# A change to a kernel

A Trainium2 kernel in raw Bass. Each change is traced through the code before it is run; then its result is given, and at the end why.

## The inputs

From the reference program:

~~~python
kernel_name = 'mk_adaln_ffn_d1_seqx_r4_e369a4'
~~~

The reference program's inputs, by name, type and shape:

~~~text
x: float32 [4, 512, 512]
itok_B_0_3: int32 [4]
L0_cond_W_base: float32 [512, 512]
L0_cond_Wt: float32 [512, 512]
L0_cond_A: float32 [4, 16, 512]
L0_cond_B_w: float32 [4, 512, 16]
L0_cond_Wp: float32 [512, 512]
L0_cond_scaling: float32 [4]
L0_ffn_gate_w: float32 [16, 512]
L0_ffn_w_gate: float32 [16, 352, 512]
L0_ffn_w_up: float32 [16, 352, 512]
L0_ffn_w_down: float32 [16, 512, 352]
~~~

## The kernel

This version passes the check below. Parts that the changes do not touch are left out, as marked.

~~~python
# ... lines 1 to 4 stand in the diff
F32 = mybir.dt.float32
F32R = mybir.dt.float32r
BF16 = mybir.dt.bfloat16
I32 = mybir.dt.int32
U32 = mybir.dt.uint32
ALU = mybir.AluOpType
ACT = mybir.ActivationFunctionType
AX_X = mybir.AxisListType.X
NBATCH, SEQ, H = 4, 512, 512
NADAPT, RANK = 4, 16
NEXP, INTER, TOPK = 16, 352, 2
NTOK = NBATCH * SEQ
KH = H // P
RR = NADAPT * RANK
CH = NTOK // P
CPB = CH // NBATCH
NSEL = CH * TOPK
KI = -(-INTER // P)
ILAST = INTER - (KI - 1) * P
NTILE = (NTOK * TOPK + NEXP * (P - 1)) // P
NFULL = NTOK * TOPK // P
TQ = 48
GU = 2 * INTER
# ... lines 28 to 36 stand in the diff
    with ExitStack() as ctx:
        sem_names = []
        def sem(name):
            sem_names.append(name)
            return ctx.enter_context(nc.semaphore(name))
        arena0 = -(-nc.sbuf_base // 64) * 64
        arena_size = nc.sbuf_usable_end // 64 * 64 - arena0
        def region(start, size):
            at = [start]
            def place(name, shape, dt):
                nbytes = 2 if dt == BF16 else 4
                for s in shape[1:]:
                    nbytes *= s
                nbytes = -(-nbytes // 32) * 32
                assert at[0] + nbytes <= start + size, (name, at[0] + nbytes - start - size)
                t = nc.alloc_sbuf_tensor_at(name, shape, dt, offset=arena0 + at[0])
                at[0] += nbytes
                return t
            return place
        SLOT = EW * 4
        o_hi, o_lo, o_raw = 0, NSPLIT * SLOT, 2 * NSPLIT * SLOT
        o_b = o_raw + NRAW * SLOT
        B_SIZE = 36864
        o_c = o_b + B_SIZE
        C_SIZE = arena_size - o_c
        weights = region(0, o_b)
        w_hi = weights("w_hi", [P, NSPLIT * EW], F32R)
# ... lines 64 to 104 stand in the diff
        xg = [r_e(f"xg{i}", [P, H], F32) for i in range(NXG)]
        xt_hi = [r_e(f"xt_hi{i}", [P, H], F32R) for i in range(2)]
        xt_lo = [r_e(f"xt_lo{i}", [P, H], F32R) for i in range(2)]
        sg = [r_e(f"sg{i}", [P, INTER], F32) for i in range(2)]
# ... lines 109 to 111 left out
        ys = [r_e(f"ys{i}", [P, H], F32) for i in range(NYS)]
        r_c = region(o_c, C_SIZE)
        we_hi = [r_c(f"we_hi{i}", [P, KH, H], F32R) for i in range(2)]
        we_lo = [r_c(f"we_lo{i}", [P, KH, H], F32R) for i in range(2)]
        cs = r_c("cs", [P, CW], F32)
# ... lines 117 to 131 stand in the diff
            sem("d_" + n) for n in ("cst", "rc", "small", "wt", "wpt", "wb", "wbt", "adp", "scl")]
# ... lines 133 to 153 stand in the diff
        m_xt, m_gu, m_ht, m_dn = sem("m_xt"), sem("m_gu"), sem("m_ht"), sem("m_dn")
        a_xt, v_xt, a_sg, v_h, a_ht, v_ht, a_ys = [
            sem(n) for n in ("a_xt", "v_xt", "a_sg", "v_h", "a_ht", "v_ht", "a_ys")]
        blk = ctx.enter_context(nc.Block())
        @contextmanager
        def in_use(eng, count, t):
            if t < NFULL:
                yield
            else:
                with eng.If(count > t):
                    yield
        def tile_value(eng, row, t, hi):
            return eng.value_load(tabs[0:1, row, t:t + 1], min_val=0, max_val=hi)
# ... lines 167 to 216 stand in the diff
                e.dma_start(dst, src).then_inc(s, 16)
            load(small_sb[:], small, d_small)
            load(wt_sb[:], wt, d_wt)
            load(wpt_sb[:], wpt, d_wpt)
            load(scl_sb[:], scl, d_scl)
# ... lines 222 to 246 stand in the diff
                for i, (a, b) in enumerate(pairs):
                    mm = e.matmul(dst, a, b, start=first and i == 0, stop=last and i == len(pairs) - 1)
# ... lines 249 to 299 stand in the diff
                    e.matmul(dst, hi, wlo, start=False, stop=False)
                    mm = e.matmul(dst, lo, whi, start=False, stop=k == KH - 1)
                mm.then_inc(m_y, 1)
            def ranks():
# ... lines 304 to 312 stand in the diff
                mm.then_inc(m_rk, 1)
            def slot_tables():
                e.wait_ge(v_ohm, 1)
                e.wait_ge(p_ohq, 1)
                for j in range(NSEL):
                    mm = e.matmul(bank[4][:, 0:2 * TQ], oh_m[:, j], oh_q[:, j].rearrange("p a n -> p (a n)"),
                                  start=j == 0, stop=j == NSEL - 1)
                mm.then_inc(m_tb, 1)
            for c in range(CH):
# ... lines 322 to 332 stand in the diff
                with in_use(e, count, t):
                    e.wait_ge(d_g[t % NXG], 16 * (t // NXG + 1))
                    if t >= 1:
                        e.wait_ge(v_xt, t)
                    for k in range(KH):
                        mm = e.transpose(bank[0][:, k * P:(k + 1) * P], xg[t % NXG][:, k * P:(k + 1) * P], ident)
                    mm.then_inc(m_xt, 1)
            def h_turn(t):
                with in_use(e, count, t):
# ... lines 342 to 346 left out
                    for k in range(KI):
                        w = P if k < KI - 1 else ILAST
                        mm = e.transpose(bank[1][0:w, k * P:(k + 1) * P], hh[t % 2][:, k * P:k * P + w], ident)
                    mm.then_inc(m_ht, 1)
            def gate_up(t):
                with in_use(e, count, t):
# ... lines 353 to 359 stand in the diff
                        hi, lo = (v[t % 2][:, k * P:(k + 1) * P] for v in (xt_hi, xt_lo))
                        for a, w, last in ((hi, w_hi, False), (hi, w_lo, False), (lo, w_hi, True)):
                            for s in range(2):
                                mm = e.matmul(bank[2 + 2 * s + t % 2][:, 0:INTER], a,
                                              w[:, bass.ds(at + (k * GU + s * INTER), INTER)],
                                              start=k == 0 and a is hi and w is w_hi,
                                              stop=k == KH - 1 and last)
                    mm.then_inc(m_gu, 1)
            def down(t):
                with in_use(e, count, t):
# ... lines 370 to 376 stand in the diff
                        n = P if k < KI - 1 else ILAST
                        hi, lo = (v[t % 2][0:n, k * P:(k + 1) * P] for v in (ht_hi, ht_lo))
                        for a, w, last in ((hi, w_hi, False), (hi, w_lo, False), (lo, w_hi, True)):
                            mm = e.matmul(bank[6 + t % 2][:], a, w[0:n, bass.ds(at + (GUW + k * H), H)],
                                          start=k == 0 and a is hi and w is w_hi, stop=k == KI - 1 and last)
                    mm.then_inc(m_dn, 1)
            x_turn(0)
            for t in range(NTILE + 1):
# ... lines 385 to 388 left out
                if t < NTILE:
                    gate_up(t)
                if t >= 1:
                    down(t - 1)
# ... lines 393 to 406 stand in the diff
                    e.wait_ge(v_ws, n + 1)
                    if b >= 2 and i == 0:
                        e.wait_ge(m_y, CPB * (b - 1))
                    e.activation(we_hi[b % 2][:, i], wsum[n % 2][:], ACT.Copy).then_inc(a_whi, 1)
            def y_stage(c):
                e.wait_ge(m_y, c + 1)
                if c >= 2:
# ... lines 414 to 438 stand in the diff
                    if t >= 2:
                        e.wait_ge(m_gu, t - 1)
                    e.activation(xt_hi[t % 2][:], bank[0][:], ACT.Copy).then_inc(a_xt, 1)
            def h_evac(t):
                with in_use(e, count, t):
                    e.wait_ge(m_ht, t + 1)
                    if t >= 2:
                        e.wait_ge(m_dn, t - 1)
                    e.activation(ht_hi[t % 2][:], bank[1][:, 0:KI * P], ACT.Copy).then_inc(a_ht, 1)
            def silu(t):
                with in_use(e, count, t):
                    e.wait_ge(m_gu, t + 1)
                    if t >= 2:
                        e.wait_ge(v_h, t - 1)
                    e.activation(sg[t % 2][:], bank[2 + t % 2][:, 0:INTER], ACT.Silu).then_inc(a_sg, 1)
            def y_weighted(t):
                with in_use(e, count, t):
                    if t == 0:
                        e.wait_ge(v_w, 1)
                    e.wait_ge(m_dn, t + 1)
                    if t >= NYS:
# ... lines 460 to 480 stand in the diff
            def step(ins):
                done[0] += 1
                ins.then_inc(v_chain, 1)
                e.wait_ge(v_chain, done[0])
            def over_e(v):
                return v.unsqueeze(2).to_broadcast([P, CH, NEXP])
            def over_c(v):
                return v.unsqueeze(1).to_broadcast([P, CH, NEXP])
            e.wait_ge(d_cst, 16)
# ... lines 490 to 509 stand in the diff
                    if n == 0:
                        e.wait_ge(d_wbt, 16)
                    e.wait_ge(m_we, n + 1)
                    if n >= 2:
# ... lines 514 to 519 stand in the diff
            done[0] += 2
# ... lines 521 to 528 stand in the diff
            step(e.scalar_tensor_tensor(t1[:], sh[:], 0.0, rev, ALU.is_ge, ALU.mult))
            step(e.tensor_reduce(r1[:], t1[:], AX_X, ALU.max))
            step(e.tensor_tensor(oh1[:], rev, over_e(r1[:]), ALU.is_equal))
            step(e.scalar_tensor_tensor(sh2[:], oh1[:], -3.0e38, sh[:], ALU.mult, ALU.add))
            step(e.tensor_reduce(m2[:], sh2[:], AX_X, ALU.max))
# ... lines 534 to 537 left out
            e.tensor_tensor(chosen[:], oh1[:], oh2[:], ALU.add).then_inc(v_cho, 1)
            e.wait_ge(a_exp, 1)
# ... lines 540 to 544 left out
            step(e.reciprocal(cA[:], sm[:]))
            step(e.tensor_tensor(e1[:], e1[:], cA[:], ALU.mult))
            step(e.tensor_tensor(e2[:], e2[:], cA[:], ALU.mult))
            step(e.scalar_tensor_tensor(den[:], e1[:], 1e-20, e2[:], ALU.add, ALU.add))
# ... lines 549 to 555 stand in the diff
            thr = rc[:, R_THR:R_THR + 16].unsqueeze(1).to_broadcast([P, NEXP, 16])
            step(e.tensor_tensor(t1[:], cnt.unsqueeze(2).to_broadcast([P, NEXP, 16]), thr, ALU.is_gt))
            step(e.tensor_reduce(ntile, t1[:], AX_X, ALU.add))
            cum = rc[:, R_CUM:R_CUM + 256].rearrange("p (a n) -> p a n", n=NEXP)
            step(e.tensor_tensor(t1[:], ntile.unsqueeze(1).to_broadcast([P, NEXP, NEXP]), cum, ALU.mult))
# ... lines 561 to 567 stand in the diff
                step(e.tensor_tensor(t1[:], oh[:], rank[:], ALU.mult))
                step(e.tensor_reduce(slot[:, k * CH:(k + 1) * CH], t1[:], AX_X, ALU.add))
            step(e.tensor_copy(slot_i[:], slot))
            step(e.tensor_single_scalar(part_i[:], slot_i[:], P - 1, ALU.bitwise_and))
            step(e.tensor_copy(place_f[:], part_i[:]))
            step(e.tensor_single_scalar(part_i[:], slot_i[:], 7, ALU.arith_shift_right))
# ... lines 574 to 594 stand in the diff
            step(e.tensor_tensor(t3, rf[:, 0].unsqueeze(2).to_broadcast([1, TQ, 5]),
# ... lines 596 to 618 stand in the diff
            def h_low(t):
                with in_use(e, count, t):
                    e.wait_ge(a_ht, t + 1)
                    e.tensor_tensor(ht_lo[t % 2][:], bank[1][:, 0:KI * P], ht_hi[t % 2][:], ALU.subtract).then_inc(v_ht, 1)
            def product(t):
                with in_use(e, count, t):
                    e.wait_ge(a_sg, t + 1)
# ... lines 626 to 658 stand in the diff
                e.tensor_tensor(oh_q[:, k * CH:(k + 1) * CH, 1], oh_q[:, k * CH:(k + 1) * CH, 0],
                                w[:].unsqueeze(2).to_broadcast([P, CH, TQ]), ALU.mult).then_inc(p_chain, 1)
            e.wait_ge(p_chain, TOPK)
            tok = cs[:, C_TOK:C_TOK + CH].unsqueeze(2).to_broadcast([P, CH, TQ])
            for k in range(TOPK):
# ... lines 664 to 670 stand in the diff
            for i in range(2):
                e.wait_ge(d_y[i], 16 * (CH // 2))
            e.wait_ge(d_out, 16)
            def gather(t):
# ... lines 675 to 680 left out
            def scatter(t):
                with in_use(e, count, t):
# ... lines 683 to 685 left out
                    e.indirect_dma_start(out=out, out_offset=bass.IndirectOffsetOnAxis(ap=sidx[:, t:t + 1], axis=0),
                                         in_=ys[t % NYS][:], in_offset=None, bounds_check=NTOK - 1,
                                         oob_is_err=False, compute_op=ALU.add).then_inc(d_s, 16)
# ... lines 689 to 696 left out
def kernel(**inputs):
# ... lines 698 to 700 left out
    get = {k: np.asarray(v) for k, v in inputs.items()}
    def chunks(a):
        return a.reshape(KH, P, -1).transpose(1, 0, 2)
    cst = np.zeros((P, CW), np.float32)
# ... lines 705 to 711 stand in the diff
    rcst[:, R_REV:R_REV + NEXP] = NEXP - np.arange(NEXP)
    rcst[:, R_THR:R_THR + 16] = P * np.arange(16)
    rcst[:, R_CUM:R_CUM + 256] = np.tril(np.ones((NEXP, NEXP))).reshape(-1)
    rcst[:, R_IM:R_IM + P] = np.arange(P)
    rcst[:, R_TH3:R_TH3 + 5] = NSPLIT * np.arange(1, 6)
    x = get["x"]
# ... lines 718 to 727 stand in the diff
    dn[:, :INTER] = get["L0_ffn_w_down"].transpose(0, 2, 1)
    dn = dn.reshape(NEXP, KI, P, H).transpose(0, 2, 1, 3).reshape(NEXP, P, DW)
    arrays = {
        "cst": cst, "rcst": rcst, "small": small, "adp": adp, "scl": scl,
# ... lines 732 to 742 left out
~~~

## The check

Each version is built for the chip and then run in the instruction-level simulator with its race detector on. The run must end, and the outputs must be finite and agree with the reference within bounds. A version can fail by a data race, a semaphore race, a deadlock, NaN or inf, wrong values, a read of memory that it has not written, or a refusal by the build. The simulator fills memory that was never written with NaN and refuses most reads of bytes that still belong to an earlier tile. The race detector takes semaphore waits and drains, with what follows from them, as order. Queue order serves between TensorE's matmuls and transposes, except in the row-tile case below; on another engine it does not order a compute instruction's write after an earlier compute instruction's read, whatever the distance. It also counts as data races, when nothing orders them, two engines on one PSUM bank and 32-partition quadrant, reads included; two matmuls from different row tiles of one tiling mode into one bank and quadrant; and two Pool instructions in which different Q7 cores both read or both write the same 16 partitions, the cores being counted from each operand's start partition. A wait on an engine's compute instruction covers its earlier compute instructions. Most reads of SBUF or PSUM bytes last written under another tensor's name are refused, padding included.

## Change 1, to the kernel above

~~~diff
--- before.py
+++ after.py
@@ -1,4 +1,4 @@
-from contextlib import ExitStack, contextmanager
+from contextlib import ExitStack, contextmanager, nullcontext
 import concourse.bass as bass
 from concourse import mybir
 P = 128
@@ -28,9 +28,12 @@
 GUW = KH * GU
 DW = KI * H
 EW = GUW + DW
+WIDE = 5 * NEXP
 NRAW, NSPLIT = 2, 3
+C_LOAD = 9
 NXG, NYS = 4, 3
 SKIP = 4096
+SM = 3 * P
 C_ID, C_IQ, C_TOK, C_ADP, CW = 0, P, P + TQ, P + TQ + CH, P + TQ + CH + 1
 R_TRI, R_ONE, R_REV, R_THR, R_CUM, R_TH3, R_IM, RW = 0, P, 2 * P, 2 * P + 16, 2 * P + 32, 2 * P + 288, 2 * P + 293, 3 * P + 293
 def build(nc, cst, rcst, small, adp, scl, wt, wpt, wb, wbt, xt, x, wall, out):
@@ -64,41 +67,47 @@
         w_lo = weights("w_lo", [P, NSPLIT * EW], F32R)
         w_raw = weights("w_raw", [P, NRAW * EW], F32)
         r_hi0 = region(o_hi, SLOT)
-        oh_m = r_hi0("oh_m", [P, NSEL, P], F32)
+        x_st = [r_hi0(f"x_st{i}", [P, KH, SEQ], F32) for i in range(2)]
+        mqg = r_hi0("mqg", [RR, 2, NBATCH, NEXP], F32)
+        oh_m = region(o_hi, SLOT)("oh_m", [P, NSEL, P], F32)
         r_hi12 = region(o_hi + SLOT, 2 * SLOT)
-        x_raw = r_hi12("x_raw", [P, NBATCH, KH, SEQ], F32)
+        x_hi = r_hi12("x_hi", [P, NBATCH, KH, SEQ], F32R)
         wsum = [r_hi12("wsum0", [P, H], F32)]
         r_lo0 = region(o_lo, SLOT)
         oh_q = r_lo0("oh_q", [P, NSEL, 2, TQ], F32)
-        g_sb = r_lo0("g_sb", [P, KH, RR], F32)
-        mqg = r_lo0("mqg", [RR, NBATCH, NEXP], F32)
         tok_f, emp_f = [r_lo0(n, [P, TQ], F32) for n in ("tok_f", "emp_f")]
+        small_sb = region(o_lo, SLOT)("small_sb", [P, KH, SM], F32)
         r_lo12 = region(o_lo + SLOT, 2 * SLOT)
-        x_hi = [r_lo12(f"x_hi{i}", [P, KH, SEQ], F32R) for i in range(2)]
-        x_lo = [r_lo12(f"x_lo{i}", [P, KH, SEQ], F32R) for i in range(2)]
+        x_lo = r_lo12("x_lo", [P, NBATCH, KH, SEQ], F32R)
         wsum.append(r_lo12("wsum1", [P, H], F32))
         r_raw0 = region(o_raw, SLOT)
         rc = r_raw0("rc", [P, RW], F32)
         tri = r_raw0("tri", [P, P], BF16)
         ones = r_raw0("ones", [P, P], BF16)
-        rt = [r_raw0(f"rt{i}", [P, CH, NEXP], F32) for i in range(7)]
-        chosen = r_raw0("chosen", [P, CH, NEXP], BF16)
-        cc = [r_raw0(f"cc{i}", [P, CH], F32) for i in range(12)]
-        slot_f, place_f, tile_f = [r_raw0(n, [P, NSEL], F32) for n in ("slot_f", "place_f", "tile_f")]
-        slot_i, part_i = [r_raw0(n, [P, NSEL], I32) for n in ("slot_i", "part_i")]
-        trows = [r_raw0(f"trow{i}", [1, 1, TQ], F32) for i in range(3)]
-        run_i = r_raw0("run_i", [1, TQ], I32)
-        t_row = r_raw0("t_row", [P, TQ, NEXP], F32)
+        r_g = region(o_raw + 4096, SLOT - 4096)
+        gt_sb = r_g("gt_sb", [P, H], F32)
+        g_hi, g_lo = [r_g(n, [P, KH, P], F32R) for n in ("g_hi", "g_lo")]
+        lt_sb = [r_g(f"lt_sb{i}", [NEXP, SEQ], F32) for i in range(2)]
+        r_t = region(o_raw + 4096, SLOT - 4096)
+        rt = [r_t(f"rt{i}", [P, CH, NEXP], F32) for i in range(7)]
+        chosen = r_t("chosen", [P, CH, NEXP], BF16)
+        cc = [r_t(f"cc{i}", [P, CH], F32) for i in range(12)]
+        slot_f, place_f, tile_f = [r_t(n, [P, NSEL], F32) for n in ("slot_f", "place_f", "tile_f")]
+        slot_i, part_i = [r_t(n, [P, NSEL], I32) for n in ("slot_i", "part_i")]
+        t_row = r_t("t_row", [1, TQ, NEXP], F32)
+        trows = [r_t(f"trow{i}", [1, 1, TQ], F32) for i in range(3)]
+        run_i = r_t("run_i", [1, TQ], I32)
         r_raw1 = region(o_raw + SLOT, SLOT)
         wt_sb = r_raw1("wt_sb", [P, KH, H], F32)
         wpt_sb = r_raw1("wpt_sb", [P, KH, H], F32)
         r_b = region(o_b, B_SIZE)
         wbt_sb = r_b("wbt_sb", [P, KH, H], F32)
         wb_sb = r_b("wb_sb", [P, KH, H], F32)
-        mqt = r_b("mqt", [RR, NBATCH, H], F32)
+        mq_hi = [r_b(f"mq_hi{i}", [P, H], F32R) for i in range(2)]
+        mq_lo = [r_b(f"mq_lo{i}", [P, H], F32R) for i in range(2)]
+        p_st = r_b("p_st", [P, H], F32R)
         p_sb = r_b("p_sb", [RR, H], F32)
-        qt_sb = r_b("qt_sb", [RR, H], F32)
-        small_sb = r_b("small_sb", [P, KH, 3 * RR], F32)
+        qt_sb = r_b("qt_sb", [P, H], F32)
         q_sb = r_b("q_sb", [P, KH, RR], F32)
         y_st = [r_b(f"y_st{i}", [P, H], F32) for i in range(2)]
         r_e = region(o_b, B_SIZE)
@@ -117,15 +126,15 @@
         wtab = r_c("wtab", [P, TQ], F32)
         gidx = r_c("gidx", [P, TQ], U32)
         sidx = r_c("sidx", [P, TQ], U32)
-        tabs = r_c("tabs", [1, 5, TQ], I32)
-        mask = r_c("mask", [RR, NBATCH], F32)
-        adp_sb = r_c("adp_sb", [RR, NBATCH], I32)
-        scl_sb = r_c("scl_sb", [RR, 1], F32)
-        T_EXP, T_RAW, T_SPL, T_NEW, T_CNT = range(5)
+        T_RUN, T_RAW, T_SPL, T_NEW, T_CNT, T_REX, NTAB = range(7)
+        tabs = r_c("tabs", [1, NTAB, TQ], I32)
+        mask = r_c("mask", [P, NBATCH], F32)
+        adp_sb = r_c("adp_sb", [P, NBATCH], I32)
+        scl_sb = r_c("scl_sb", [P, 1], F32)
         ident = cs[:, C_ID:C_ID + P]
-        at_s = small_sb[:, :, 0:RR]
-        bw_s = small_sb[:, :, RR:2 * RR]
-        gt_s = small_sb[:, :, 2 * RR:3 * RR]
+        at_s = small_sb[:, :, 0:P]
+        bw_s = small_sb[:, :, P:2 * P]
+        gt_s = small_sb[:, :, 2 * P:3 * P]
         bank = [ctx.enter_context(nc.psum_tensor(f"bank{i}", [P, 512], F32)) for i in range(8)]
         y_dram = nc.dram_tensor("y_rows", [NTOK, H], F32, kind="Internal").ap()
         d_cst, d_rc, d_small, d_wt, d_wpt, d_wb, d_wbt, d_adp, d_scl = [
@@ -133,21 +142,22 @@
         d_x = [sem(f"d_x{b}") for b in range(NBATCH)]
         d_out = sem("d_out")
         d_y = [sem(f"d_y{i}") for i in range(2)]
-        m_p, m_qt, m_q, m_qg, m_g, m_lg, m_rk, m_tb = [
-            sem("m_" + n) for n in ("p", "qt", "q", "qg", "g", "lg", "rk", "tb")]
+        m_p, m_qt, m_q, m_qg, m_g, m_gt, m_lt, m_lg, m_rk, m_tb = [
+            sem("m_" + n) for n in ("p", "qt", "q", "qg", "g", "gt", "lt", "lg", "rk", "tb")]
         m_we = sem("m_we")
         m_y = sem("m_y")
-        a_p, a_qt, a_exp = sem("a_p"), sem("a_qt"), sem("a_exp")
-        a_xhi, p_xlo = sem("a_xhi"), sem("p_xlo")
+        a_p, a_qt, a_g, a_ghi, a_lt, a_exp = [sem("a_" + n) for n in ("p", "qt", "g", "ghi", "lt", "exp")]
+        a_xhi, v_xlo = sem("a_xhi"), sem("v_xlo")
         v_ws, a_whi, p_wlo = sem("v_ws"), sem("a_whi"), sem("p_wlo")
         a_y = sem("a_y")
-        v_mask, v_mqt, v_q, v_mqg, v_g = [sem("v_" + n) for n in ("mask", "mqt", "q", "mqg", "g")]
+        v_mask, v_mq, v_mqlo, v_q, v_mqg, v_plo, v_glo = [
+            sem("v_" + n) for n in ("mask", "mq", "mqlo", "q", "mqg", "plo", "glo")]
         v_sh, v_cho, v_ohm, v_q1, v_tab, v_idx, v_w = [
             sem("v_" + n) for n in ("sh", "cho", "ohm", "q1", "tab", "idx", "w")]
         v_zero = sem("v_zero")
         p_ohq = sem("p_ohq")
         v_chain, p_chain = sem("v_chain"), sem("p_chain")
-        d_w = [sem(f"d_w{i}") for i in range(2)]
+        d_w = [sem(f"d_w{i}") for i in range(NRAW)]
         d_g = [sem(f"d_g{i}") for i in range(NXG)]
         d_s = sem("d_s")
         a_gu, a_dn, v_gu, v_dn = sem("a_gu"), sem("a_dn"), sem("v_gu"), sem("v_dn")
@@ -167,50 +177,47 @@
         def tile_count(eng):
             eng.wait_ge(v_tab, 1)
             return tile_value(eng, T_CNT, 0, NTILE)
-        def load_weights(e, count, t):
-            with in_use(e, count, t):
-                if t >= NRAW:
-                    e.wait_ge(v_dn, t - 1)
-                new = tile_value(e, T_NEW, t, 1)
-                with e.If(new > 0):
-                    ex = tile_value(e, T_EXP, t, NEXP - 1)
-                    ring = tile_value(e, T_RAW, t, NRAW - 1)
-                    e.dma_start(w_raw[:, bass.ds(ring * EW, EW)],
-                                wall[bass.ds(ex, 1)].rearrange("a p n -> p (a n)")).then_inc(d_w[t % 2], 16)
-                with e.Else():
-                    if t >= 2:
-                        e.wait_ge(d_w[t % 2], 16 * (t // 2))
-                    e.sem_inc(d_w[t % 2], 16)
-        def split_step(e, count, t, part, own):
+        def load_weights(e, runs, r):
+            with e.If(runs > r) if r >= TOPK else nullcontext():
+                if r >= NRAW:
+                    e.wait_ge(v_dn, r - NRAW + 1)
+                ex = tile_value(e, T_REX, r, NEXP - 1)
+                e.dma_start(w_raw[:, r % NRAW * EW:(r % NRAW + 1) * EW],
+                            wall[bass.ds(ex, 1)].rearrange("a p n -> p (a n)")).then_inc(d_w[r % NRAW], 16)
+        def split_weights(e, count, t, part, own):
             gu = part == "gu"
             off, n = (0, GUW) if gu else (GUW, DW)
+            act = own is a_gu or own is a_dn
             with in_use(e, count, t):
-                new = tile_value(e, T_NEW, t, 1)
-                with e.If(new > 0):
-                    src = tile_value(e, T_RAW, t, NRAW - 1)
-                    dst = tile_value(e, T_SPL, t, NSPLIT - 1)
-                    s_at, d_at = e.snap(src * EW), e.snap(dst * EW)
-                    act = own is a_gu or own is a_dn
+                if t == 0:
                     if act:
-                        e.wait_ge(d_w[t % 2], 16 * (t // 2 + 1))
-                        if t == 0:
-                            e.wait_ge(m_tb, 1)
-                        elif t < NSPLIT:
-                            e.wait_ge(m_y, CH)
+                        e.wait_ge(d_w[0], 16)
+                        e.wait_ge(m_tb, 1)
+                    else:
+                        e.wait_ge(a_gu if gu else a_dn, 1)
+                    split_part(e, act, off, off, n, own)
+                else:
+                    new = tile_value(e, T_NEW, t, 1)
+                    with e.If(new > 0):
+                        run = tile_value(e, T_RUN, t, NEXP - 1)
+                        src = tile_value(e, T_RAW, t, NRAW - 1)
+                        dst = tile_value(e, T_SPL, t, NSPLIT - 1)
+                        if act:
+                            e.wait_ge(d_w[0], ((run >> 1) + 1) * 16)
+                            e.wait_ge(d_w[1], ((run + 1) >> 1) * 16)
+                            if t < NSPLIT:
+                                e.wait_ge(m_y, CH)
+                            else:
+                                e.wait_ge(m_gu if gu else m_dn, t - 2)
                         else:
-                            e.wait_ge(m_gu if gu else m_dn, t - 2)
-                    else:
-                        e.wait_ge(a_gu if gu else a_dn, t + 1)
-                    raw = w_raw[:, bass.ds(s_at + off, n)]
-                    hi = w_hi[:, bass.ds(d_at + off, n)]
-                    if act:
-                        e.activation(hi, raw, ACT.Copy).then_inc(own, 1)
-                    else:
-                        e.tensor_tensor(w_lo[:, bass.ds(d_at + off, n)], raw, hi, ALU.subtract).then_inc(own, 1)
-                with e.Else():
-                    if t >= 1:
-                        e.wait_ge(own, t)
-                    e.sem_inc(own, 1)
+                            e.wait_ge(a_gu if gu else a_dn, run + 1)
+                        split_part(e, act, e.snap(src * EW) + off, e.snap(dst * EW) + off, n, own)
+        def split_part(e, act, src, dst, n, own):
+            raw, hi = w_raw[:, bass.ds(src, n)], w_hi[:, bass.ds(dst, n)]
+            if act:
+                e.activation(hi, raw, ACT.Copy).then_inc(own, 1)
+            else:
+                e.tensor_tensor(w_lo[:, bass.ds(dst, n)], raw, hi, ALU.subtract).then_inc(own, 1)
         @blk.sync
         def _(e):
             def load(dst, src, s):
@@ -222,25 +229,27 @@
             load(adp_sb[:], adp, d_adp)
             load(cs[:], cst, d_cst)
             load(wb_sb[:], wb, d_wb)
-            load(x_raw[:, 0], xt[0], d_x[0])
+            for b in range(2):
+                load(x_st[b][:], xt[b], d_x[b])
             load(wbt_sb[:], wbt, d_wbt)
-            for b in range(1, NBATCH):
-                load(x_raw[:, b], xt[b], d_x[b])
             load(rc[:], rcst, d_rc)
+            for b in range(2, NBATCH):
+                e.wait_ge(v_xlo, b - 1)
+                load(x_st[b % 2][:], xt[b], d_x[b])
             for c in range(CH):
-                if c == 2:
+                if c == 1:
                     e.dma_start(out, x).then_inc(d_out, 16)
                 e.wait_ge(a_y, c + 1)
                 e.dma_start(y_dram[c * P:(c + 1) * P, :], y_st[c % 2][:]).then_inc(d_y[c % 2], 16)
-                if c == CPB * 2:
-                    count = tile_count(e)
+                if c == C_LOAD:
+                    e.wait_ge(v_tab, 1)
+                    runs = e.value_load(tabs[0:1, T_CNT, 1:2], min_val=TOPK, max_val=NEXP)
                     e.wait_ge(v_ohm, 1)
                     e.wait_ge(p_ohq, 1)
-                    load_weights(e, count, 0)
-                if c == CPB * 2 + 1:
-                    load_weights(e, count, 1)
-            for t in range(2, NTILE):
-                load_weights(e, count, t)
+                if c in (C_LOAD, C_LOAD + 1):
+                    load_weights(e, runs, c - C_LOAD)
+            for r in range(2, NEXP):
+                load_weights(e, runs, r)
         @blk.tensor
         def _(e):
             def k_sum(dst, pairs, first=True, last=True):
@@ -249,51 +258,68 @@
                 return mm
             e.wait_ge(d_small, 16)
             e.wait_ge(d_wt, 16)
-            k_sum(bank[0][0:RR, :], [(at_s[:, k], wt_sb[:, k]) for k in range(KH)]).then_inc(m_p, 1)
+            k_sum(bank[0][:], [(at_s[:, k], wt_sb[:, k]) for k in range(KH)]).then_inc(m_p, 1)
             e.wait_ge(d_wpt, 16)
-            k_sum(bank[1][0:RR, :], [(bw_s[:, k], wpt_sb[:, k]) for k in range(KH)]).then_inc(m_qt, 1)
+            k_sum(bank[1][:], [(bw_s[:, k], wpt_sb[:, k]) for k in range(KH)]).then_inc(m_qt, 1)
             e.wait_ge(d_cst, 16)
             e.wait_ge(a_qt, 1)
             for k in range(KH):
-                mm = e.transpose(bank[2][:, k * RR:(k + 1) * RR], qt_sb[:, k * P:(k + 1) * P], ident[0:RR, 0:RR])
+                mm = e.transpose(bank[2][:, k * RR:(k + 1) * RR], qt_sb[0:RR, k * P:(k + 1) * P], ident[0:RR, 0:RR])
             mm.then_inc(m_q, 1)
             e.wait_ge(v_q, 1)
             k_sum(bank[3][0:RR, 0:NEXP], [(q_sb[:, k], gt_s[:, k, 0:NEXP]) for k in range(KH)]).then_inc(m_qg, 1)
             e.wait_ge(d_wb, 16)
-            e.wait_ge(a_p, 1)
+            e.wait_ge(a_p, 2)
+            k_sum(bank[4][:], [(gt_s[:, k], wb_sb[:, k]) for k in range(KH)], last=False)
             e.wait_ge(v_mqg, 1)
-            for i in range(KH):
-                mm = k_sum(bank[4][:, i * RR:(i + 1) * RR],
-                           [(wb_sb[:, k, i * P:(i + 1) * P], gt_s[:, k]) for k in range(KH)]
-                           + [(p_sb[:, i * P:(i + 1) * P], mqg[:].rearrange("p b n -> p (b n)"))])
-            mm.then_inc(m_g, 1)
+            k_sum(bank[4][:], [(mqg[:].rearrange("p a b n -> p (a b n)"), p_sb[:])], first=False).then_inc(m_g, 1)
             def w_eff(b):
+                e.wait_ge(v_mqlo, b + 1)
+                if b == 0:
+                    e.wait_ge(v_plo, 1)
                 for i in range(KH):
                     n = b * KH + i
-                    if n == 0:
-                        e.wait_ge(v_mqt, NBATCH)
                     if n >= 2:
                         e.wait_ge(v_ws, n - 1)
-                    e.matmul(bank[n % 2][:], p_sb[:, i * P:(i + 1) * P], mqt[:, b],
-                             start=True, stop=True).then_inc(m_we, 1)
+                    k_sum(bank[n % 2][:], [(p_st[:, i * P:(i + 1) * P], mq[b % 2][:]) for mq in (mq_hi, mq_lo)]
+                          ).then_inc(m_we, 1)
+            e.wait_ge(a_g, 1)
+            for k in range(KH):
+                mm = e.transpose(bank[3][:, k * P:(k + 1) * P], gt_sb[:, k * P:(k + 1) * P], ident)
+            mm.then_inc(m_gt, 1)
             w_eff(0)
-            e.wait_ge(v_g, 1)
-            for c in range(CH):
-                b, r = divmod(c, CPB)
-                if r == 0:
-                    e.wait_ge(d_x[b], 16)
-                mm = k_sum(bank[6][:, c * NEXP:(c + 1) * NEXP],
-                           [(x_raw[:, b, k, r * P:(r + 1) * P], g_sb[:, k, b * NEXP:(b + 1) * NEXP]) for k in range(KH)])
-            mm.then_inc(m_lg, 1)
+            def logits(b):
+                if b == 0:
+                    e.wait_ge(v_glo, 1)
+                e.wait_ge(v_xlo, b + 1)
+                if b >= 2:
+                    e.wait_ge(a_lt, b - 1)
+                g = slice(b * NEXP, b * NEXP + WIDE)
+                k_sum(bank[6 + b % 2][0:WIDE, :],
+                      [pair for k in range(KH) for pair in (
+                          (g_hi[:, k, g], x_hi[:, b, k]), (g_hi[:, k, g], x_lo[:, b, k]), (g_lo[:, k, g], x_hi[:, b, k]))]
+                      ).then_inc(m_lt, 1)
+            def logits_turn(b):
+                e.wait_ge(a_lt, b + 1)
+                for r in range(CPB):
+                    c = b * CPB + r
+                    mm = e.transpose(bank[5][:, c * NEXP:(c + 1) * NEXP], lt_sb[b % 2][:, r * P:(r + 1) * P],
+                                     ident[0:NEXP, 0:NEXP])
+                mm.then_inc(m_lg, 1)
+            logits(0)
+            w_eff(1)
+            for b in range(1, NBATCH):
+                logits(b)
+                logits_turn(b - 1)
+            logits_turn(NBATCH - 1)
             def y_chunk(c):
                 b, r = divmod(c, CPB)
                 if r == 0:
-                    e.wait_ge(p_xlo, b + 1)
                     e.wait_ge(p_wlo, KH * (b + 1))
                 if c >= 2:
                     e.wait_ge(a_y, c - 1)
                 for k in range(KH):
-                    hi, lo = (v[b % 2][:, k, r * P:(r + 1) * P] for v in (x_hi, x_lo))
+                    hi, lo = (v[:, b, k, r * P:(r + 1) * P] for v in (x_hi, x_lo))
                     whi, wlo = we_hi[b % 2][:, k], we_lo[b % 2][:, k]
                     dst = bank[2 + c % 2][:]
                     e.matmul(dst, hi, whi, start=k == 0, stop=False)
@@ -304,9 +330,9 @@
                 e.wait_ge(v_cho, 1)
                 flat = chosen[:].rearrange("p c n -> p (c n)")
                 W = CH * NEXP
-                e.matmul(bank[5][:, 0:W], tri[:], flat, start=True, stop=True)
+                e.matmul(bank[6][:, 0:W], tri[:], flat, start=True, stop=True)
                 for s in range(1, CH):
-                    e.matmul(bank[5][:, s * NEXP:W], ones[:], flat[:, 0:W - s * NEXP],
+                    e.matmul(bank[6][:, s * NEXP:W], ones[:], flat[:, 0:W - s * NEXP],
                              start=False, stop=True, skip_group_check=True)
                 for c in range(CH):
                     mm = e.matmul(bank[7][:, 0:NEXP], ones[:], chosen[:, c], start=c == 0, stop=c == CH - 1)
@@ -322,11 +348,11 @@
                 y_chunk(c)
                 if c == 1:
                     ranks()
-                    w_eff(1)
-                if c == 6:
+                if c == 5:
+                    w_eff(2)
+                if c == 7:
                     slot_tables()
-                    w_eff(2)
-                if c == 10:
+                if c == 9:
                     w_eff(3)
             count = tile_count(e)
             def x_turn(t):
@@ -353,7 +379,7 @@
                     ring = tile_value(e, T_SPL, t, NSPLIT - 1)
                     at = e.snap(ring * EW)
                     e.wait_ge(v_xt, t + 1)
-                    e.wait_ge(v_gu, t + 1)
+                    e.wait_ge(v_gu, tile_value(e, T_RUN, t, NEXP - 1) + 1)
                     if t >= 2:
                         e.wait_ge(v_h, t - 1)
                     for k in range(KH):
@@ -370,7 +396,7 @@
                     ring = tile_value(e, T_SPL, t, NSPLIT - 1)
                     at = e.snap(ring * EW)
                     e.wait_ge(v_ht, t + 1)
-                    e.wait_ge(v_dn, t + 1)
+                    e.wait_ge(v_dn, tile_value(e, T_RUN, t, NEXP - 1) + 1)
                     if t >= 2:
                         e.wait_ge(a_ys, t - 1)
                     for k in range(KI):
@@ -393,14 +419,18 @@
         @blk.scalar
         def _(e):
             e.wait_ge(m_p, 1)
+            e.activation(p_st[:], bank[0][:], ACT.Copy).then_inc(a_p, 1)
             e.activation(p_sb[:], bank[0][0:RR, :], ACT.Copy).then_inc(a_p, 1)
             e.wait_ge(m_qt, 1)
-            e.activation(qt_sb[:], bank[1][0:RR, :], ACT.Copy).then_inc(a_qt, 1)
+            e.activation(qt_sb[:], bank[1][:], ACT.Copy).then_inc(a_qt, 1)
             def x_split(b):
                 e.wait_ge(d_x[b], 16)
+                e.activation(x_hi[:, b], x_st[b % 2][:], ACT.Copy).then_inc(a_xhi, 1)
+            def logits_out(b):
+                e.wait_ge(m_lt, b + 1)
                 if b >= 2:
-                    e.wait_ge(m_y, CPB * (b - 1))
-                e.activation(x_hi[b % 2][:], x_raw[:, b], ACT.Copy).then_inc(a_xhi, 1)
+                    e.wait_ge(m_lg, b - 1)
+                e.activation(lt_sb[b % 2][:], bank[6 + b % 2][0:NEXP, :], ACT.Copy).then_inc(a_lt, 1)
             def w_split(b):
                 for i in range(KH):
                     n = b * KH + i
@@ -414,25 +444,31 @@
                     e.wait_ge(d_y[c % 2], 16 * (c // 2))
                 e.activation(y_st[c % 2][:], bank[2 + c % 2][:], ACT.Copy).then_inc(a_y, 1)
             x_split(0)
+            e.wait_ge(m_g, 1)
+            e.activation(gt_sb[:], bank[4][:], ACT.Copy).then_inc(a_g, 1)
+            e.wait_ge(m_gt, 1)
+            e.activation(g_hi[:].rearrange("p k n -> p (k n)"), bank[3][:], ACT.Copy).then_inc(a_ghi, 1)
+            x_split(1)
             w_split(0)
-            x_split(1)
+            logits_out(0)
+            x_split(2)
+            w_split(1)
+            logits_out(1)
+            x_split(3)
+            logits_out(2)
+            logits_out(3)
             e.wait_ge(v_sh, 1)
             e.activation(rt[1][:], rt[0][:], ACT.Exp).then_inc(a_exp, 1)
             for c in range(CH):
                 y_stage(c)
-                if c == 1:
-                    w_split(1)
                 if c == 4:
-                    x_split(2)
-                if c == 5:
                     w_split(2)
                 if c == 8:
-                    x_split(3)
-                if c == 9:
                     w_split(3)
-            count = tile_count(e)
-            split_step(e, count, 0, "gu", a_gu)
-            split_step(e, count, 0, "dn", a_dn)
+                if c == CH - 3:
+                    count = tile_count(e)
+                    split_weights(e, count, 0, "gu", a_gu)
+                    split_weights(e, count, 0, "dn", a_dn)
             def x_evac(t):
                 with in_use(e, count, t):
                     e.wait_ge(m_xt, t + 1)
@@ -460,21 +496,21 @@
                         e.wait_ge(d_s, 16 * (t - NYS + 1))
                     e.activation(ys[t % NYS][:], bank[6 + t % 2][:], ACT.Copy, scale=wtab[:, t:t + 1]).then_inc(a_ys, 1)
             x_evac(0)
-            split_step(e, count, 1, "gu", a_gu)
-            split_step(e, count, 1, "dn", a_dn)
+            split_weights(e, count, 1, "gu", a_gu)
+            split_weights(e, count, 1, "dn", a_dn)
             for t in range(NTILE + 1):
                 if t >= 1:
                     h_evac(t - 1)
                 if t + 1 < NTILE:
                     x_evac(t + 1)
                 if t + 2 < NTILE:
-                    split_step(e, count, t + 2, "gu", a_gu)
+                    split_weights(e, count, t + 2, "gu", a_gu)
                 if t < NTILE:
                     silu(t)
                 if t >= 1:
                     y_weighted(t - 1)
                 if t + 2 < NTILE:
-                    split_step(e, count, t + 2, "dn", a_dn)
+                    split_weights(e, count, t + 2, "dn", a_dn)
         @blk.vector
         def _(e):
             done = [0]
@@ -490,20 +526,36 @@
             e.wait_ge(d_adp, 16)
             e.wait_ge(d_scl, 16)
             step(e.tensor_copy(mask[:], adp_sb[:]))
-            e.tensor_scalar(mask[:], mask[:], cs[0:RR, C_ADP:C_ADP + 1], scl_sb[:, 0:1], ALU.is_equal, ALU.mult).then_inc(v_mask, 1)
+            e.tensor_scalar(mask[:], mask[:], cs[:, C_ADP:C_ADP + 1], scl_sb[:, 0:1], ALU.is_equal, ALU.mult).then_inc(v_mask, 1)
             e.wait_ge(v_mask, 1)
+            e.wait_ge(a_p, 1)
+            e.tensor_tensor(p_st[RR:P], bank[0][RR:P, :], p_st[RR:P], ALU.subtract).then_inc(v_plo, 1)
+            def masked(b):
+                if b == 0:
+                    e.wait_ge(a_qt, 1)
+                else:
+                    if b >= 2:
+                        e.wait_ge(m_we, KH * (b - 1))
+                e.tensor_scalar(mq_hi[b % 2][:], qt_sb[:], mask[:, b:b + 1], None, ALU.mult).then_inc(v_mq, 1)
+                e.wait_ge(v_mq, b + 1)
+                e.scalar_tensor_tensor(mq_lo[b % 2][:], qt_sb[:], mask[:, b:b + 1], mq_hi[b % 2][:],
+                                       ALU.mult, ALU.subtract).then_inc(v_mqlo, 1)
+            def x_low(b):
+                e.wait_ge(a_xhi, b + 1)
+                e.tensor_tensor(x_lo[:, b], x_st[b % 2][:], x_hi[:, b], ALU.subtract).then_inc(v_xlo, 1)
             e.wait_ge(m_q, 1)
             e.tensor_copy(q_sb[:].rearrange("p k r -> p (k r)"), bank[2][:, 0:KH * RR]).then_inc(v_q, 1)
-            for b in range(NBATCH):
-                if b == 0:
-                    e.wait_ge(a_qt, 1)
-                e.tensor_scalar(mqt[:, b], qt_sb[:], mask[:, b:b + 1], None, ALU.mult).then_inc(v_mqt, 1)
+            masked(0)
             e.wait_ge(m_qg, 1)
             for b in range(NBATCH):
-                ins = e.tensor_scalar(mqg[:, b], bank[3][0:RR, 0:NEXP], mask[:, b:b + 1], None, ALU.mult)
+                for a in range(2):
+                    ins = e.tensor_scalar(mqg[:, a, b], bank[3][0:RR, 0:NEXP], mask[0:RR, b:b + 1], None, ALU.mult)
             ins.then_inc(v_mqg, 1)
-            e.wait_ge(m_g, 1)
-            e.tensor_copy(g_sb[:].rearrange("p k r -> p (k r)"), bank[4][:, 0:KH * RR]).then_inc(v_g, 1)
+            masked(1)
+            x_low(0)
+            e.wait_ge(a_ghi, 1)
+            e.tensor_tensor(g_lo[:].rearrange("p k n -> p (k n)"), bank[3][:], g_hi[:].rearrange("p k n -> p (k n)"),
+                            ALU.subtract).then_inc(v_glo, 1)
             def w_sum(b):
                 for i in range(KH):
                     n = b * KH + i
@@ -514,6 +566,10 @@
                         e.wait_ge(p_wlo, n - 1)
                     e.tensor_tensor(wsum[n % 2][:], bank[n % 2][:], wbt_sb[:, i], ALU.add).then_inc(v_ws, 1)
             w_sum(0)
+            x_low(1)
+            x_low(2)
+            w_sum(1)
+            x_low(3)
             e.wait_ge(d_rc, 16)
             e.tensor_copy(tri[:], rc[:, R_TRI:R_TRI + P]).then_inc(v_chain, 1)
             e.tensor_copy(ones[:], rc[:, R_ONE:R_ONE + P]).then_inc(v_chain, 1)
@@ -521,8 +577,8 @@
             sh, ex, t1, oh1, oh2, sh2, rank = rt
             mx, r1, m2, r2, sm, e1, e2, den, w1, w2, cA, cB = cc
             rev = over_c(rc[:, R_REV:R_REV + NEXP])
-            e.wait_ge(m_lg, 1)
-            lg = bank[6][:, 0:CH * NEXP].rearrange("p (c n) -> p c n", n=NEXP)
+            e.wait_ge(m_lg, NBATCH)
+            lg = bank[5][:, 0:CH * NEXP].rearrange("p (c n) -> p c n", n=NEXP)
             step(e.tensor_reduce(mx[:], lg, AX_X, ALU.max))
             e.tensor_tensor(sh[:], lg, over_e(mx[:]), ALU.subtract).then_inc(v_sh, 1)
             e.wait_ge(v_sh, 1)
@@ -549,7 +605,6 @@
             step(e.reciprocal(cB[:], den[:]))
             step(e.tensor_tensor(w1[:], e1[:], cB[:], ALU.mult))
             step(e.tensor_tensor(w2[:], e2[:], cB[:], ALU.mult))
-            w_sum(1)
             e.wait_ge(m_rk, 1)
             cnt, ntile, end, off = (v[:, 0:NEXP] for v in (sm, e1, e2, den))
             step(e.tensor_copy(cnt, bank[7][:, 0:NEXP]))
@@ -561,7 +616,7 @@
             step(e.tensor_reduce(end, t1[:], AX_X, ALU.add))
             step(e.tensor_tensor(off, end, ntile, ALU.subtract))
             step(e.tensor_scalar(off, off, float(P), None, ALU.mult))
-            rk = bank[5][:, 0:CH * NEXP].rearrange("p (c n) -> p c n", n=NEXP)
+            rk = bank[6][:, 0:CH * NEXP].rearrange("p (c n) -> p c n", n=NEXP)
             step(e.tensor_tensor(rank[:], rk, over_c(off), ALU.add))
             slot = slot_f[:]
             for k, oh in enumerate((oh1, oh2)):
@@ -574,21 +629,25 @@
             step(e.tensor_copy(tile_f[:], part_i[:]))
             iqs = cs[:, C_IQ:C_IQ + TQ].unsqueeze(1).to_broadcast([P, NSEL, TQ])
             e.tensor_tensor(oh_q[:, :, 0], tile_f[:].unsqueeze(2).to_broadcast([P, NSEL, TQ]), iqs, ALU.is_equal).then_inc(v_q1, 1)
+            im = rc[:, R_IM:R_IM + P].unsqueeze(1).to_broadcast([P, NSEL, P])
+            e.wait_ge(v_xlo, NBATCH)
+            e.tensor_tensor(oh_m[:], place_f[:].unsqueeze(2).to_broadcast([P, NSEL, P]), im, ALU.is_equal).then_inc(v_ohm, 1)
+            masked(2)
+            w_sum(2)
             iq = cs[0:1, C_IQ:C_IQ + TQ]
             end1, nt1 = end[0:1], ntile[0:1]
             tr = t_row[0:1]
             step(e.tensor_tensor(tr, iq.unsqueeze(2).to_broadcast([1, TQ, NEXP]),
                                  end1.unsqueeze(1).to_broadcast([1, TQ, NEXP]), ALU.is_ge))
             ef, rf, tf = (v[0:1] for v in trows)
-            step(e.tensor_reduce(ef[:, 0], tr, AX_X, ALU.add))
             step(e.tensor_scalar(nt1, nt1, 0.0, None, ALU.is_gt))
             step(e.tensor_tensor(tr, tr, nt1.unsqueeze(1).to_broadcast([1, TQ, NEXP]), ALU.mult))
             step(e.tensor_reduce(rf[:, 0], tr, AX_X, ALU.add))
-            step(e.tensor_scalar(tabs[:, T_EXP], ef[:, 0], float(NEXP - 1), None, ALU.min))
+            step(e.memset(tf[:, 0, 0:1], 1.0))
             step(e.tensor_tensor(tf[:, 0, 1:TQ], rf[:, 0, 1:TQ], rf[:, 0, 0:TQ - 1], ALU.is_gt))
-            step(e.memset(tf[:, 0, 0:1], 1.0))
             step(e.tensor_copy(tabs[:, T_NEW], tf[:, 0]))
             step(e.tensor_copy(run_i[:], rf[:, 0]))
+            step(e.tensor_copy(tabs[:, T_RUN], rf[:, 0]))
             step(e.tensor_single_scalar(tabs[:, T_RAW], run_i[:], NRAW - 1, ALU.bitwise_and))
             th3 = rc[0:1, R_TH3:R_TH3 + 5]
             t3 = t_row[0:1, :, 0:5]
@@ -596,23 +655,29 @@
                                  th3.unsqueeze(1).to_broadcast([1, TQ, 5]), ALU.is_ge))
             step(e.tensor_reduce(ef[:, 0], t3, AX_X, ALU.add))
             step(e.scalar_tensor_tensor(tabs[:, T_SPL], ef[:, 0], -float(NSPLIT), rf[:, 0], ALU.mult, ALU.add))
+            te = t_row[0:1, 0:NEXP]
+            step(e.tensor_tensor(te, nt1.unsqueeze(1).to_broadcast([1, NEXP, NEXP]), cum[0:1], ALU.mult))
+            step(e.tensor_reduce(ef[:, 0, 0:NEXP], te, AX_X, ALU.add))
+            step(e.tensor_copy(tabs[:, T_CNT, 1:2], ef[:, 0, NEXP - 1:NEXP]))
+            step(e.tensor_tensor(te, iq[:, 0:NEXP].unsqueeze(2).to_broadcast([1, NEXP, NEXP]),
+                                 ef[:, 0, 0:NEXP].unsqueeze(1).to_broadcast([1, NEXP, NEXP]), ALU.is_ge))
+            step(e.tensor_reduce(rf[:, 0, 0:NEXP], te, AX_X, ALU.add))
+            step(e.tensor_scalar(tabs[:, T_REX, 0:NEXP], rf[:, 0, 0:NEXP], float(NEXP - 1), None, ALU.min))
             e.tensor_copy(tabs[:, T_CNT, 0:1], end[0:1, NEXP - 1:NEXP]).then_inc(v_tab, 1)
-            im = rc[:, R_IM:R_IM + P].unsqueeze(1).to_broadcast([P, NSEL, P])
-            e.tensor_tensor(oh_m[:], place_f[:].unsqueeze(2).to_broadcast([P, NSEL, P]), im, ALU.is_equal).then_inc(v_ohm, 1)
-            w_sum(2)
             e.wait_ge(m_tb, 1)
             step(e.tensor_scalar(tok_f[:], bank[4][:, 0:TQ], 1.0, None, ALU.subtract))
             e.tensor_copy(wtab[:], bank[4][:, TQ:2 * TQ]).then_inc(v_w, 1)
             step(e.tensor_scalar(gidx[:], tok_f[:], 0.0, None, ALU.max))
             step(e.tensor_scalar(emp_f[:], tok_f[:], 0.0, float(SKIP), ALU.is_lt, ALU.mult))
             e.tensor_tensor(sidx[:], tok_f[:], emp_f[:], ALU.add).then_inc(v_idx, 1)
+            masked(3)
             w_sum(3)
             e.wait_ge(v_ws, NBATCH * KH)
             e.memset(bank[1][ILAST:P, (KI - 1) * P:KI * P], 0.0).then_inc(v_zero, 1)
             count = tile_count(e)
-            split_step(e, count, 0, "gu", v_gu)
-            split_step(e, count, 0, "dn", v_dn)
-            def x_low(t):
+            split_weights(e, count, 0, "gu", v_gu)
+            split_weights(e, count, 0, "dn", v_dn)
+            def y_low(t):
                 with in_use(e, count, t):
                     e.wait_ge(a_xt, t + 1)
                     e.tensor_tensor(xt_lo[t % 2][:], bank[0][:], xt_hi[t % 2][:], ALU.subtract).then_inc(v_xt, 1)
@@ -626,33 +691,25 @@
                     if t >= 2:
                         e.wait_ge(m_ht, t - 1)
                     e.tensor_tensor(hh[t % 2][:], sg[t % 2][:], bank[4 + t % 2][:, 0:INTER], ALU.mult).then_inc(v_h, 1)
-            x_low(0)
-            split_step(e, count, 1, "gu", v_gu)
-            split_step(e, count, 1, "dn", v_dn)
+            y_low(0)
             for t in range(NTILE + 1):
                 if t >= 1:
                     h_low(t - 1)
                 if t + 1 < NTILE:
-                    x_low(t + 1)
-                if t + 2 < NTILE:
-                    split_step(e, count, t + 2, "gu", v_gu)
+                    y_low(t + 1)
+                    split_weights(e, count, t + 1, "gu", v_gu)
                 if t < NTILE:
                     product(t)
-                if t + 2 < NTILE:
-                    split_step(e, count, t + 2, "dn", v_dn)
+                if t + 1 < NTILE:
+                    split_weights(e, count, t + 1, "dn", v_dn)
         @blk.gpsimd
         def _(e):
-            def x_low(b):
-                e.wait_ge(a_xhi, b + 1)
-                e.tensor_tensor(x_lo[b % 2][:], x_raw[:, b], x_hi[b % 2][:], ALU.subtract).then_inc(p_xlo, 1)
             def w_low(b):
                 for i in range(KH):
                     n = b * KH + i
                     e.wait_ge(a_whi, n + 1)
                     e.tensor_tensor(we_lo[b % 2][:, i], wsum[n % 2][:], we_hi[b % 2][:, i], ALU.subtract).then_inc(p_wlo, 1)
-            x_low(0)
             w_low(0)
-            x_low(1)
             w_low(1)
             e.wait_ge(v_q1, 1)
             for k, w in enumerate((cc[8], cc[9])):
@@ -664,7 +721,6 @@
                 ins = e.tensor_tensor(oh_q[:, k * CH:(k + 1) * CH, 0], oh_q[:, k * CH:(k + 1) * CH, 0], tok, ALU.mult)
             ins.then_inc(p_ohq, 1)
             for b in (2, 3):
-                x_low(b)
                 w_low(b)
             count = tile_count(e)
             e.wait_ge(v_idx, 1)
@@ -705,7 +761,7 @@
     cst[:, C_ID:C_ID + P] = np.eye(P)
     cst[:, C_IQ:C_IQ + TQ] = np.arange(TQ)
     cst[:, C_TOK:C_TOK + CH] = np.arange(CH) * P + np.arange(P)[:, None] + 1
-    cst[:, C_ADP] = np.arange(P) // RANK
+    cst[:, C_ADP] = np.arange(P) % RR // RANK
     rcst = np.zeros((P, RW), np.float32)
     rcst[:, R_TRI:R_TRI + P] = np.triu(np.ones((P, P)), 1)
     rcst[:, R_ONE:R_ONE + P] = 1
@@ -718,10 +774,10 @@
     xt = x.reshape(NBATCH, SEQ, KH, P).transpose(0, 3, 2, 1)
     at = chunks(get["L0_cond_A"].reshape(RR, H).T)
     bw = chunks(get["L0_cond_B_w"].transpose(1, 0, 2).reshape(H, RR))
-    gt = chunks(np.concatenate([get["L0_ffn_gate_w"].T] * NBATCH, axis=1))
-    small = np.concatenate([at, bw, gt], axis=2)
-    adp = np.repeat(get["itok_B_0_3"][None, :], RR, axis=0)
-    scl = np.repeat(get["L0_cond_scaling"], RANK)[:, None]
+    gt = chunks(get["L0_ffn_gate_w"].T)
+    small = np.concatenate([at] * 2 + [bw] * 2 + [gt] * (P // NEXP), axis=2)
+    adp = np.repeat(get["itok_B_0_3"][None, :], P, axis=0)
+    scl = np.tile(np.repeat(get["L0_cond_scaling"], RANK), P // RR)[:, None]
     gu = np.concatenate([get[n].transpose(0, 2, 1).reshape(NEXP, KH, P, INTER) for n in ("L0_ffn_w_gate", "L0_ffn_w_up")], axis=3)
     gu = gu.transpose(0, 2, 1, 3).reshape(NEXP, P, GUW)
     dn = np.zeros((NEXP, KI * P, H), np.float32)
~~~

### Trace

1. Hunks in order.
   - Import and constants: `nullcontext`, WIDE = 80, C_LOAD = 9, SM = 384.
   - Layout: x_st, x_hi, x_lo, mqg, small_sb, g_hi/g_lo, lt_sb, r_t, mq_hi/mq_lo, p_st, `tabs` rows, 128-row mask.
   - Semaphores: m_gt, m_lt, a_g, a_ghi, a_lt, v_xlo, v_mq, v_mqlo, v_plo, v_glo.
   - Weights: loads by run, splits only at new runs.
   - Sync: x staging in two buffers.
   - PE: duplicated P/Q, F32R w_eff and logits, bank 5/6/7 swaps.
   - ACT: new order. Vector: masked, x_low, run tables, lookahead t+1. Pool: loses x_low. Host arrays are duplicated.

2. Space. EW = 2816 + 1536 = 4352, so SLOT = 17408.
   - r_hi0: 2·8192 + 512 = 16896. r_hi12 and r_lo12: 32768 + 2048 = 34816 = 2·SLOT exactly.
   - r_raw0: 2720 + 512 = 3232, under 4096. r_g: 10240; r_t: 12928, against 13312.
   - r_b ends at 35840 of 36864.
   - o_c = 8·17408 + 36864 = 176128. r_c holds 32768 + 800 + 576 + 1152 + 96 = 35392, total 211520. The change adds 192 bytes. The Trainium skill gives about 208 KiB (212992), leaving 1472 less the alignment of `nc.sbuf_base`. It fits unless the base is unusually high.

3. p_st. ACT writes all 128 rows from bank 0 (`a_p` 1), then p_sb from rows 0–63. Vector waits `a_p` ≥ 1 and reads `bank[0][RR:P, :]`. Can the two readers collide? ACT's second read is in quadrants 0–1 and Vector's in 2–3; the skill's PSUM page lets different quadrants proceed. Rows 0–63 then hold hi and 64–127 lo. mq has duplicated rows, so K = 128 against mq_hi and mq_lo gives the full product. w_eff(0) waits `v_plo`, and PE waited `a_p` ≥ 2 and `a_qt` before banks 0 and 1 are rewritten.

4. mq buffers. masked(2) overwrites buffer 0 after `m_we` ≥ 4. w_eff(0) had waited `v_mqlo` ≥ 1, so Vector's own earlier read of mq_hi[0] is covered too. masked(3) uses `m_we` ≥ 8 likewise.

5. Gate. bank 4 gets 128 rows: eight copies of the gate times wb, then `[(mqg..., p_sb[:])], first=False` on rows (a, b, n). Transposed in bank 3, columns b·16 .. b·16+80 start with batch b; b = 3 ends at 128. bank 3's earlier mqg read is finished because `a_g` follows `m_g`, which follows `v_mqg`. ACT makes g_hi, Vector waits `a_ghi` for g_lo, PE waits `v_glo`. Three hi/lo products keep the logits close to fp32.

6. x staging. Sync loads x_st[0] again after `v_xlo` ≥ 1, which follows `a_xhi` ≥ 1, so both readers are done. oh_m lies on x_st and waits `v_xlo` ≥ 4; mqg at 16384 lies beyond its 16384 bytes. y_chunk lost its `p_xlo` wait, but logits(3) on the same PE queue waited `v_xlo` ≥ 4.

7. Logit loop. logits(2) into bank 6 waits `a_lt` ≥ 1; logits(3) into bank 7 waits 2. logits_out(2) into lt_sb[0] waits `m_lg` ≥ 1. Order test: ACT x_split(2) needs logits_out(0), needing PE logits(0), needing only w_eff(0), v_glo and x_low(0). Vector x_low(2) then runs, w_sum(1) frees w_eff(1), ACT w_split(1) follows, then logits(1). x_low(3) needs x_split(3) after logits_out(1). No cycle. ranks reuses banks 6 and 7 after turn(3) waited `a_lt` ≥ 4; Vector reads bank 5 after `m_lg` ≥ 4.

8. Overlay r_t on r_g. The first write (mx) follows `m_lg` ≥ 4, which is after every PE read of gt_sb, g_hi, g_lo and lt_sb, and the results are written under their new names before use. Load 0 over slot 0 of w_raw waits `v_tab`, `v_ohm` and `p_ohq`; rc, cc[8], cc[9], place_f and chosen have no later reader.

9. Middle of the kernel. ACT stops in w_split(2) after y_stage(4). PE y_chunk(5) needs `a_y` ≥ 4, held, then w_eff(2), needing `v_mqlo` ≥ 3; Vector reaches masked(2) after oh_m. y_chunk(6) needs `a_y` ≥ 5, held. slot_tables after chunk 7 needs v_ohm and p_ohq, both earlier. w_split(3) after y_stage(8) needs w_eff(3) after chunk 9, which needs `a_y` ≥ 8. masked(3) follows `m_tb`. Sync waits for `v_tab` at c = 9; nothing before v_tab needs chunk 10's store. No cycle here either.

10. Run tables. ef[n] counts nonempty experts up to n, ef[15] is the run total, and the sum of `iq >= ef` gives expert r. Top-2 makes at least two runs, so r = 0, 1 may load unconditionally. rf is overwritten only after T_SPL's step. Every read column of `tabs` is written before v_tab.

11. Semaphores by run. Run 1 waits d_w[0] ≥ 16 and d_w[1] ≥ 16; run 2 waits 32 and 16; run 3 waits 32 and 32. Could load 2's partial increments satisfy a wait meant for load 0? Load 2 waits `v_dn` ≥ 1, which follows `a_dn` ≥ 1, after ACT saw d_w[0] = 16; so no. Expressions such as `(run >> 1) + 1` as wait values depend on the builder; register values and expressions are described as lowered.

12. Split reuse. A new run at tile t takes the slot of run−3, last used at tile t−3 or earlier; `m_gu`/`m_dn` ≥ t−2 covers it. First use of slots 1 and 2 follows `m_y` ≥ CH or, later, m_gu. Slot 0 follows `m_tb`; Vector's tok_f reads are covered by `v_mq` and `v_ws` waits before w_lo is written.

13. Lookahead. At loop t ACT's gu(t+2) may need load r, thus v_dn for run r−2, first tile at most t. Vector issues dn(t) in loop t−1 after product(t−1), whose silu(t−1) ACT issued in loop t−1. Loop 0: gu(2) needs only split 0. Loop 1: gu(3) needs dn(1), after silu(0). The last trips are guarded by `in_use`.

14. No fault remains on the printed lines. The riskiest access is load r into a w_raw slot without the old per-tile counts; `e.wait_ge(v_dn, r - NRAW + 1)` closes it, since v_dn follows both gu and dn reads on both engines. The forecast is a pass, with residual risk in the builder's register waits and the tight arena.

Verdict before the run: it passes the check (chance of passing: 83 in 100).

### Result

The version passed the check.

## Why change 1 passed

A near version deadlocked:

~~~text
DeadlockException: Deadlock detected!
simulate(): machine quiescent with 47 timeline(s) still parked — deadlock:
  core 0 I-164: parked on SemWait { wait: SyncWait { sync_type: semaphore, id: 135, ant_name: Some("v_xlo"), wait_mode: sem_ge_imm, wait_value: Some(2), wait_reg: None }, receive_overhead_ns: 0 }
  core 0 I-17161: parked on SemWait { wait: SyncWait { sync_type: semaphore, id: 131, ant_name: Some("a_ghi"), wait_mode: sem_ge_imm, wait_value: Some(1), wait_reg: None }, receive_overhead_ns: 7 }
[cut]
~~~

From that version to this one:

~~~diff
--- before.py
+++ after.py
@@ -284,9 +284,9 @@
                     k_sum(bank[n % 2][:], [(p_st[:, i * P:(i + 1) * P], mq[b % 2][:]) for mq in (mq_hi, mq_lo)]
                           ).then_inc(m_we, 1)
-            w_eff(0)
             e.wait_ge(a_g, 1)
             for k in range(KH):
                 mm = e.transpose(bank[3][:, k * P:(k + 1) * P], gt_sb[:, k * P:(k + 1) * P], ident)
             mm.then_inc(m_gt, 1)
+            w_eff(0)
             def logits(b):
                 if b == 0:
@@ -566,6 +566,6 @@
                         e.wait_ge(p_wlo, n - 1)
                     e.tensor_tensor(wsum[n % 2][:], bank[n % 2][:], wbt_sb[:, i], ALU.add).then_inc(v_ws, 1)
+            w_sum(0)
             x_low(1)
-            w_sum(0)
             x_low(2)
             w_sum(1)
~~~

The easiest place to break is the ring PE, ACT, Vector around `g_lo`. Vector stands at `e.wait_ge(a_ghi, 1)` before it reaches `w_sum(0)`. ACT gives `a_ghi` only after `m_gt`, and PE gives `m_gt` with the four transposes of `gt_sb`. In `w_eff(0)`, the third product (n = 2) waits `v_ws` ≥ 1, which only `w_sum(0)` can give.

This version issues the transposes before `w_eff(0)`. They need only `a_g`, and ACT's copy behind it needs `m_g`, so `a_ghi` arrives, Vector makes `g_lo`, and `w_sum(0)` feeds `w_eff(0)`.

The near version called `w_eff(0)` first. PE stopped at n = 2, `m_gt` never came, and Vector stayed on `a_ghi` ≥ 1, which is the wait in the message for I-17161. I-164 on `v_xlo` ≥ 2 is likely Sync's load for b = 3: `x_low(0)` was done, while `x_low(1)` stood behind the `a_ghi` wait.

The `w_sum(0)` and `x_low(1)` swap does not decide it by the code: ACT runs `x_split(1)` before `w_split(0)`, and either order leaves `w_sum(0)` after the `a_ghi` wait. That swap alone was not run. The rule, an engine's in-order stream with waits in a cycle, comes from the code and the message.

On a chip. No chip run of this version is shown, and a pass in the simulator leaves that open.

The trace in hindsight. The forecast was right. Step 7 comes closest, tracing the order across PE, ACT and Vector, but it goes back only to `logits(0)` and takes `w_eff(0)` as given. It never tests that `w_eff(0)` needs `v_ws` from a Vector stream held at `a_ghi`, so the order of the transposes and `w_eff(0)` went unweighed. Step 14 named the `w_raw` load as riskiest instead.

The recount agrees, including 211520 bytes in step 2 and the run 1 to 3 waits in step 11.

The pass settles two open doubts: the builder takes `((run >> 1) + 1) * 16` as a wait value, and the arena fits.

To carry over. When a change adds a stage that crosses PE, ACT and Vector, place it against a two-buffer loop on PE: if the loop's third trip waits for Vector, every PE result that Vector waits for earlier, directly or through ACT, must be issued on PE before that trip.
